# A change to a kernel

A Trainium2 kernel in raw Bass. Each change is traced through the code before it is run; then its result is given, and at the end why.

## The inputs

The reference program's inputs, by name, type and shape:

~~~text
x: float32 [16, 256, 256]
ctx_1024: float32 [16, 256, 256]
mask_BxS2_bk1: bool [16, 256]
g_xattn: float32 [1]
g_ffn: float32 [1]
L0_xattn_Wq: float32 [256, 1024]
L0_xattn_Wkv: float32 [256, 2048]
L0_xattn_Wo: float32 [1024, 256]
L0_xattn_bo: float32 [256]
L0_ffn_gate_W: float32 [8, 256]
L0_ffn_gate_b: float32 [8]
L0_ffn_wi_W: float32 [1024, 256]
L0_ffn_wi_b: float32 [1024]
L0_ffn_wo_W: float32 [256, 1024]
L0_ffn_wo_b: float32 [256]
L0_ffn_lora_A: float32 [8, 4, 256]
L0_ffn_lora_B: float32 [8, 1024, 4]
~~~

## The kernel

This version passes the check below. Parts that the changes do not touch are left out, as marked.

~~~python
import concourse.bass as bass
from concourse import mybir
from contextlib import ExitStack
def gated_cross_attention_and_lora_ffn(nc, x, ctxT, mask, g_xattn, g_ffn, Wq, Wkv, Wo, bo, gateA, gate_b,
                                       wiT, wi_b, woT, wo_b, loraB, out):
    F32, F32R, U8 = mybir.dt.float32, mybir.dt.float32r, mybir.dt.uint8
    ALU, ACT, AX = mybir.AluOpType, mybir.ActivationFunctionType, mybir.AxisListType
    B, T, D = x.shape
    M = ctxT.shape[3]
    INNER = Wq.shape[1]
    DH = 64
    H = INNER // DH
    NP = H // 2
    NG = NP // 2
    KC = D // 128
    JC = M // 128
    IT = T // 128
    F = wiT.shape[1]
    FC = F // 128
    E, ER = gate_b.shape[1], loraB.shape[0]
    R = ER // E
    GA = E + ER
    SCALE = DH ** -0.5
    LO_BOUND, HI_BOUND = 0.006737947, 148.41316
    EPS = 1e-5
    with ExitStack() as ctx:
        def sb(name, shape, dt=F32):
            return ctx.enter_context(nc.sbuf_tensor(name, shape, dt))
        def pair_of(name, shape):
            return sb(name + "_hi", shape, F32R), sb(name + "_lo", shape, F32R)
        wq = pair_of("wq", [128, KC, INNER])
        wk = pair_of("wk", [128, KC, INNER])
        wv = pair_of("wv", [128, KC, INNER])
        wo = pair_of("wo", [128, NP, D])
        wi = pair_of("wi", [128, KC, F])
# ... lines 36 to 42 stand in the diff
        lo_rows = sb("lo_rows", [128, 1])
        gates = sb("gates", [128, 2])
        tgate = sb("tgate", [128, 2])
        bo_row = sb("bo_row", [128, D])
        fb_row = sb("fb_row", [128, D])
        gb_row = sb("gb_row", [128, E])
        mask_u8 = sb("mask_u8", [128, B * JC], U8)
        bound = sb("bound", [128, B * JC])
        bound_b = sb("bound_b", [128, 2, JC])
        x_in = sb("x_in", [128, IT, D])
        stats = sb("stats", [128, IT, 6])
        moments = sb("moments", [128, IT, 2])
        var_eps = sb("var_eps", [128, IT])
        rstd = sb("rstd", [128, IT])
        xT = pair_of("xT", [128, KC, T])
        c_in = sb("c_in", [128, KC, M])
# ... lines 59 to 67 stand in the diff
        stats2 = sb("stats2", [128, IT, 6])
        moments2 = sb("moments2", [128, IT, 2])
# ... lines 70 to 76 stand in the diff
        ranked = sb("ranked", [128, IT, E])
        first = sb("first", [128, IT])
        chosen = sb("chosen", [128, IT, E])
        down = sb("down", [128, IT, ER])
        down_s = sb("down_s", [128, IT, 128], F32R)
        downT = sb("downT", [128, T], F32R)
        inter = pair_of("inter", [128, FC, T])
        s_ps = [ctx.enter_context(nc.psum_tensor(f"s_ps{i}", [128, 2, JC, T], F32)) for i in range(2)]
        o_ps = [ctx.enter_context(nc.psum_tensor(f"o_ps{i}", [128, 2, T], F32)) for i in range(2)]
        g_ps = [ctx.enter_context(nc.psum_tensor(f"g_ps{i}", [128, 512], F32)) for i in range(2)]
        per, sems = {}, {}
        def event(name, n, dma=False):
            sems[name] = ctx.enter_context(nc.semaphore(name))
            per[name] = (n, 16 if dma else 1)
            return sems[name]
        x_loaded = event("x_loaded", 1, True)
        ctx_loaded = event("ctx_loaded", 1, True)
        res_loaded = event("res_loaded", 1, True)
        y_stored = event("y_stored", 1, True)
# ... lines 96 to 100 left out
        pv_mm = event("pv_mm", NP)
# ... lines 102 to 104 left out
        downT_mm = event("downT_mm", 1)
        up_mm = event("up_mm", 4)
# ... lines 107 to 116 stand in the diff
        downT_ready = event("downT_ready", 1)
        inter_hi = event("inter_hi", 4)
        q_lo = event("q_lo", NG)
        k_lo = event("k_lo", NG)
        bound_set = event("bound_set", 1)
        stats_done = event("stats_done", 2)
        moments_done = event("moments_done", 2)
        var_ready = event("var_ready", 1)
# ... lines 125 to 132 stand in the diff
        moments2_done = event("moments2_done", 2)
        var2_ready = event("var2_ready", 1)
        x2_normed = event("x2_normed", 1)
        x2T_lo = event("x2T_lo", 1)
        pick = event("pick", 8)
        down_ready = event("down_ready", 1)
        inter_lo = event("inter_lo", 4)
        y_ready = event("y_ready", IT)
        rstd_ready = event("rstd_ready", 1)
        rstd2_ready = event("rstd2_ready", 1)
# ... lines 143 to 151 stand in the diff
        w_lo = ctx.enter_context(nc.semaphore("w_lo"))
        pool_const = ctx.enter_context(nc.semaphore("pool_const"))
        dve_const = ctx.enter_context(nc.semaphore("dve_const"))
        act_const = ctx.enter_context(nc.semaphore("act_const"))
        def wait(eng, sem, b, k=0):
            n, unit = per_of(sem)
            value = b * (n * unit) + (k + 1) * unit
            if isinstance(b, int) and value <= 0:
                return
            eng.wait_ge(sem, value)
        def per_of(sem):
            for name, s in sems.items():
                if s is sem:
                    return per[name]
# ... lines 166 to 233 stand in the diff
                    .then_inc(x_loaded, 16)
            def load_ctx(b):
                wait(sp, ctx_lo, b, -1)
                sp.dma_start(c_in[:, :, :], ctxT[bass.ds(b, 1), :, :, :].rearrange("a p k m -> p (a k) m")) \
                    .then_inc(ctx_loaded, 16)
            def load_residual(b):
                wait(sp, y_ready, b, -1)
                sp.dma_start(x2[:, :, :], x[bass.ds(b, 1), :, :].rearrange("a (i p) d -> p (a i) d", p=128)) \
                    .then_inc(res_loaded, 16)
            def store(b):
                wait(sp, y_ready, b, IT - 1)
                sp.dma_start(out[bass.ds(b, 1), :, :].rearrange("a (i p) d -> p (a i) d", p=128), x2n[:, :, :]) \
                    .then_inc(y_stored, 16)
            def iteration(t):
                who = who_runs(t)
                if "n" in who:
                    load_x(seq(t, "n"))
                    load_ctx(seq(t, "n"))
                if "c" in who:
# ... lines 253 to 262 stand in the diff
            sp.dma_start(bo_row[:, :], bo[0:1, :].to_broadcast([128, D])).then_inc(small_loaded, 16)
# ... lines 264 to 281 stand in the diff
                iteration(t)
            iteration(B - 1)
            iteration(B)
# ... lines 285 to 303 stand in the diff
                wait(pool, ready, b)
                pool.tensor_tensor(out_[:, :], var[:, :], neg_half[:, :], ALU.pow).then_inc(done, 1)
            def split_o(b, g):
                wait(pool, wo_mm, b, -1)
                wait(pool, o_hi, b, g)
                s = 2 * (g % 2)
# ... lines 310 to 336 stand in the diff
            with pool.Fori(2, B - 1) as t:
# ... lines 338 to 341 left out
        def _(act):
            def evac(out_, in_, done, func=ACT.Copy):
# ... lines 344 to 367 stand in the diff
                elif what == "k":
                    wait(act, k_mm, s, k)
                    wait(act, s_mm, s, 2 * k - 3)
                    evac(kT[0][:, k % 2, :, :], src.rearrange("p (a t) -> p a t", a=2), k_hi)
                elif what == "v":
# ... lines 373 to 387 stand in the diff
                    evac(downT[:, :], src[:, 0:T], downT_ready)
                elif what == "up":
                    wait(act, up_mm, s, k)
                    wait(act, y_mm, s, -1)
                    evac(inter[0][:, 2 * k:2 * k + 2, :], src.rearrange("p (f t) -> p f t", f=2), inter_hi, ACT.Relu)
            def split_ctx(b):
                wait(act, ctx_loaded, b)
# ... lines 395 to 432 stand in the diff
            with act.Fori(2, B - 1) as t:
# ... lines 434 to 437 left out
        def _(pe):
            def three(out_, lhs, rhs, cut_l, cut_r, start, stop):
                pe.matmul(out_, cut_l(lhs[0]), cut_r(rhs[0]), start=start, stop=False)
                pe.matmul(out_, cut_l(lhs[0]), cut_r(rhs[1]), start=False, stop=False)
                return pe.matmul(out_, cut_l(lhs[1]), cut_r(rhs[0]), start=False, stop=stop)
            def scores(b, p):
                wait(pe, exp_done, b, p - 2)
                wait(pe, q_lo, b, p // 2)
                wait(pe, k_lo, b, p // 2)
                slot, a = p // 2 % 2, p % 2
                ps = s_ps[p % 2]
                for j in range(JC):
                    for part, (l, r) in enumerate(((0, 0), (0, 1), (1, 0))):
                        for h in range(2):
                            rows = slice(64 * h, 64 * h + 64)
                            last = pe.matmul(ps[:, h, j, :], kT[l][rows, slot, a, 128 * j:128 * j + 128],
# ... lines 454 to 475 stand in the diff
                            last = three(ps[:, T * a:T * a + T], wq, xT, lambda w: w[:, c, cols],
                                         lambda w: w[:, c, :], c == 0, c == KC - 1)
# ... lines 478 to 483 stand in the diff
                            last = three(ps[:, M * a:M * a + M], wk, cT, lambda w: w[:, c, cols],
                                         lambda w: w[:, c, :], c == 0, c == KC - 1)
                    last.then_inc(k_mm, 1)
# ... lines 487 to 492 stand in the diff
                    last.then_inc(v_mm, 1)
                elif what == "xT":
                    wait(pe, x_normed, s)
                    for c in range(KC):
# ... lines 497 to 499 left out
                    last.then_inc(xT_mm, 1)
                elif what == "wo":
                    wait(pe, o_lo, s, NG - 1)
# ... lines 503 to 505 left out
                    last.then_inc(wo_mm, 1)
# ... lines 507 to 525 left out
                elif what == "up":
                    wait(pe, x2T_lo, s)
                    wait(pe, downT_ready, s)
# ... lines 529 to 535 left out
                    last.then_inc(up_mm, 1)
                elif what == "y":
                    wait(pe, inter_lo, s, 3)
                    for f in range(FC):
                        last = three(ps[:, 0:D], inter, wf, lambda w: w[:, f, 128 * k:128 * k + 128],
# ... lines 541 to 564 stand in the diff
            iteration(B - 1)
            iteration(B)
        @block.vector
        def _(dve):
            def sub(out_, in_, hi, done):
                dve.tensor_tensor(out_, in_, as_f32(hi), ALU.subtract).then_inc(done, 1)
            def clip(b, p):
# ... lines 572 to 589 stand in the diff
                    dve.bn_stats(st[:, i, :], src[:, i, :]).then_inc(done, 1)
                wait(dve, done, b, IT - 1)
                dve.tensor_copy(ve[:, 0:1], st[:, IT - 1, 0:1])
                for i in range(IT):
                    dve.bn_aggr(mo[:, i, :], st[:, i, :]).then_inc(mdone, 1)
                wait(dve, mdone, b, IT - 1)
                dve.tensor_scalar(ve[:, :], mo[:, :, 1], EPS, None, ALU.add).then_inc(ready, 1)
            def normalise(dst, src, mo, rs, ready, done, b):
                wait(dve, ready, b)
                for i in range(IT):
                    last = dve.tensor_scalar(dst[:, i, :], src[:, i, :], mo[:, i, 0:1], rs[:, i:i + 1],
                                             ALU.subtract, ALU.mult)
                last.then_inc(done, 1)
            def choose(b, ps):
# ... lines 604 to 613 left out
                dve.tensor_tensor(ranked[:, :, :], ranked[:, :, :], rank[:, :, :], ALU.mult).then_inc(pick, 1)
# ... lines 615 to 624 left out
                last.then_inc(pick, 1)
                wait(dve, pick, b, 6)
                wait(dve, downT_mm, b, -1)
                dve.tensor_copy(down_s[:, :, 2 * ER:3 * ER], down[:, :, :])
# ... lines 629 to 640 stand in the diff
                    wait(dve, k_hi, s, k)
                    sub(kT[1][:, k % 2, :, :], two, kT[0][:, k % 2, :, :], k_lo)
                elif what == "xT":
                    wait(dve, xT_hi, s)
                    sub(xT[1][:, :, :], two, xT[0][:, :, :], xT_lo)
                elif what == "wo":
                    wait(dve, wo_mm, s, k)
# ... lines 648 to 659 stand in the diff
                    wait(dve, inter_hi, s, k)
                    dve.scalar_tensor_tensor(inter[1][:, 2 * k:2 * k + 2, :], two, 0.0,
                                             as_f32(inter[0][:, 2 * k:2 * k + 2, :]), ALU.max,
                                             ALU.subtract).then_inc(inter_lo, 1)
                elif what == "y":
                    wait(dve, y_mm, s, k)
                    wait(dve, x2_biased, s)
                    dve.scalar_tensor_tensor(x2n[:, k, :], src[:, 0:D], tgate[:, 1:2], x2[:, k, :],
                                             ALU.mult, ALU.add).then_inc(y_ready, 1)
# ... lines 669 to 723 stand in the diff
            with dve.Fori(2, B - 1) as t:
# ... lines 725 to 727 left out
def kernel(**inputs):
# ... lines 729 to 733 left out
    B, M, D = a["ctx_1024"].shape
    E, R, _ = a["L0_ffn_lora_A"].shape
    F = a["L0_ffn_wi_W"].shape[0]
    feeds = {
# ... lines 738 to 748 left out
        "wiT": a["L0_ffn_wi_W"].T,
        "wi_b": a["L0_ffn_wi_b"].reshape(1, -1),
        "woT": a["L0_ffn_wo_W"].T,
# ... lines 752 to 758 stand in the diff
        arrays[f"in_{name}"] = value
        args.append(nc.dram_tensor(f"in_{name}", value.shape, _mybir.dt.from_np(value.dtype),
                                   kind="ExternalInput").ap())
    out = nc.dram_tensor("out_y", a["x"].shape, _mybir.dt.float32, kind="ExternalOutput").ap()
# ... lines 763 to 765 left out
~~~

## The check

Each version is built for the chip and then run in the instruction-level simulator with its race detector on. The run must end, and the outputs must be finite and agree with the reference within bounds. A version can fail by a data race, a semaphore race, a deadlock, NaN or inf, wrong values, a read of memory that it has not written, or a refusal by the build. The simulator fills memory that was never written with NaN and refuses most reads of bytes that still belong to an earlier tile. The race detector takes semaphore waits and drains, with what follows from them, as order. Queue order serves between TensorE's matmuls and transposes, except in the row-tile case below; on another engine it does not order a compute instruction's write after an earlier compute instruction's read, whatever the distance. It also counts as data races, when nothing orders them, two engines on one PSUM bank and 32-partition quadrant, reads included; two matmuls from different row tiles of one tiling mode into one bank and quadrant; and two Pool instructions in which different Q7 cores both read or both write the same 16 partitions, the cores being counted from each operand's start partition. A wait on an engine's compute instruction covers its earlier compute instructions. Most reads of SBUF or PSUM bytes last written under another tensor's name are refused, padding included.

## Change 1, to the kernel above

~~~diff
--- before.py
+++ after.py
@@ -36,7 +36,6 @@
         wf = pair_of("wf", [128, FC, D])
         lora_w = sb("lora_w", [128, F], F32R)
         gate_w = sb("gate_w", [128, KC, GA])
-        stage = sb("stage", [128, 1024])
         ident = sb("ident", [128, 128])
         neg_half = sb("neg_half", [128, IT])
         rank = sb("rank", [128, IT, E])
@@ -59,9 +58,11 @@
         cT = pair_of("cT", [128, KC, M])
         qT = pair_of("qT", [128, 2, 2, T])
         kT = pair_of("kT", [128, 2, 2, M])
-        v = sb("v", [128, JC, NP, 3, DH])
-        probs = sb("probs", [128, 2, 2, JC, T])
-        den = sb("den", [128, 2, T])
+        v = pair_of("v", [128, JC, NP, 3, DH])
+        exp_s = sb("exp_s", [128, 2, JC, T])
+        probs = pair_of("probs", [128, 2, 2, JC, T])
+        den_T = sb("den_T", [128, T])
+        den_inv = sb("den_inv", [128, T // 32])
         o_raw = sb("o_raw", [128, 4, T])
         oT = pair_of("oT", [128, NP, T])
         x2 = sb("x2", [128, IT, D])
@@ -70,7 +71,7 @@
         var_eps2 = sb("var_eps2", [128, IT])
         rstd2 = sb("rstd2", [128, IT])
         x2n = sb("x2n", [128, IT, D])
-        x2T_full = sb("x2T_full", [128, KC, T])
+        x2T_full = x2n[:, :, :]
         x2T = pair_of("x2T", [128, KC, T])
         logits = sb("logits", [128, IT, E])
         top = sb("top", [128, IT])
@@ -107,10 +108,11 @@
         y_mm = event("y_mm", IT)
         q_hi = event("q_hi", NG)
         k_hi = event("k_hi", NG)
-        v_ready = event("v_ready", 4)
+        v_hi = event("v_hi", 4)
         xT_hi = event("xT_hi", 1)
         ctx_hi = event("ctx_hi", 1)
         exp_done = event("exp_done", NP)
+        probs_hi = event("probs_hi", NP)
         den_copied = event("den_copied", NP)
         o_hi = event("o_hi", NG)
         x2T_hi = event("x2T_hi", 1)
@@ -125,8 +127,12 @@
         x_normed = event("x_normed", 1)
         xT_lo = event("xT_lo", 1)
         ctx_lo = event("ctx_lo", 1)
-        probs_ready = event("probs_ready", NP)
-        den_inv = event("den_inv", NP)
+        v_lo = event("v_lo", 4)
+        clipped = event("clipped", NP)
+        probs_lo = event("probs_lo", NP)
+        den_turned = event("den_turned", NP)
+        inverted = event("inverted", NP)
+        inv_spread = event("inv_spread", NP)
         o_normed = event("o_normed", NP)
         x2_ready = event("x2_ready", IT)
         stats2_done = event("stats2_done", 2)
@@ -143,9 +149,7 @@
         res_biased = event("res_biased", 1)
         x2_biased = event("x2_biased", 1)
         o_lo = event("o_lo", NG)
-        w_loaded = [ctx.enter_context(nc.semaphore(f"w_loaded{i}")) for i in range(2)]
-        early_loaded = ctx.enter_context(nc.semaphore("early_loaded"))
-        late_loaded = ctx.enter_context(nc.semaphore("late_loaded"))
+        w_loaded = [ctx.enter_context(nc.semaphore(f"w_loaded{i}")) for i in range(4)]
         small_loaded = ctx.enter_context(nc.semaphore("small_loaded"))
         lora_loaded = ctx.enter_context(nc.semaphore("lora_loaded"))
         w_hi = ctx.enter_context(nc.semaphore("w_hi"))
@@ -166,68 +170,84 @@
             raise KeyError
         def as_f32(ap):
             return ap.bitcast(F32)
-        UNITS = [
-            [("k", "b", 1, k_lo), ("v", "b", 2, v_ready)],
-            [("q", "b", 2, q_lo), ("wo", "c", 0, x2_ready)],
-            [("k", "b", 2, k_lo), ("wo", "c", 1, x2_ready)],
-            [("q", "b", 3, q_lo), ("v", "b", 3, v_ready), ("x2T", "c", 0, x2T_hi), ("gate", "c", 0, down_ready)],
-            [("k", "b", 3, k_lo), ("downT", "c", 0, downT_ready), ("up", "c", 0, inter_lo),
-             ("up", "c", 1, inter_lo), ("xT", "n", 0, xT_lo)],
-            [("q", "n", 0, q_lo), ("up", "c", 2, inter_lo), ("up", "c", 3, inter_lo)],
-            [("k", "n", 0, k_lo), ("v", "n", 0, v_ready), ("y", "c", 0, y_ready)],
-            [("y", "c", 1, y_ready), ("q", "n", 1, q_lo), ("v", "n", 1, v_ready)],
+        SCHEDULE = [
+            [("scores", "b", 1), ("clip", "b", 1), ("o_parts", "c", 3), ("k", "b", 1), ("probs_hi", "b", 1),
+             ("probs_lo", "b", 1), ("residual", "c", 0), ("v", "b", 2), ("apply", "b", 0), ("den", "b", 0),
+             ("norm", "b", 0)],
+            [("scores", "b", 2), ("clip", "b", 2), ("q", "b", 2), ("probs_hi", "b", 2), ("probs_lo", "b", 2),
+             ("wo", "c", 0), ("x_stats", "n", 0), ("apply", "b", 1), ("den", "b", 1), ("norm", "b", 1)],
+            [("scores", "b", 3), ("clip", "b", 3), ("k", "b", 2), ("probs_hi", "b", 3), ("probs_lo", "b", 3),
+             ("wo", "c", 1), ("x2_stats", "c", 0), ("apply", "b", 2), ("den", "b", 2), ("norm", "b", 2)],
+            [("scores", "b", 4), ("clip", "b", 4), ("q", "b", 3), ("probs_hi", "b", 4), ("probs_lo", "b", 4),
+             ("x2_norm", "c", 0), ("v", "b", 3), ("x_norm", "n", 0), ("x2_bias", "c", 0), ("apply", "b", 3),
+             ("den", "b", 3), ("x2T", "c", 0), ("norm", "b", 3), ("o_parts", "b", 0)],
+            [("scores", "b", 5), ("clip", "b", 5), ("k", "b", 3), ("probs_hi", "b", 5), ("gate", "c", 0),
+             ("probs_lo", "b", 5), ("xT", "n", 0), ("ctx", "n", 0), ("apply", "b", 4), ("den", "b", 4),
+             ("norm", "b", 4), ("o_parts", "b", 1)],
+            [("scores", "b", 6), ("clip", "b", 6), ("downT", "c", 0), ("q", "n", 0), ("probs_hi", "b", 6),
+             ("probs_lo", "b", 6), ("up", "c", 0), ("apply", "b", 5), ("den", "b", 5), ("up", "c", 1),
+             ("norm", "b", 5)],
+            [("scores", "b", 7), ("clip", "b", 7), ("up", "c", 2), ("probs_hi", "b", 7), ("probs_lo", "b", 7),
+             ("k", "n", 0), ("v", "n", 0), ("apply", "b", 6), ("den", "b", 6), ("up", "c", 3),
+             ("norm", "b", 6), ("o_parts", "b", 2)],
+            [("scores", "n", 0), ("clip", "n", 0), ("y", "c", 0), ("probs_hi", "n", 0), ("probs_lo", "n", 0),
+             ("q", "n", 1), ("v", "n", 1), ("apply", "b", 7), ("den", "b", 7), ("y", "c", 1),
+             ("norm", "b", 7)],
         ]
-        bank_of, order = {}, []
-        for step in UNITS:
-            for u in step:
-                bank_of[u[0], u[1], u[2]] = len(order) % 2
-                order.append(u)
-        assert len(order) % 2 == 0 and len(UNITS) == NP
+        FREES = {"q": q_lo, "k": k_lo, "v": v_lo, "xT": xT_lo, "wo": x2_ready, "x2T": x2T_hi,
+                 "gate": down_ready, "downT": downT_ready, "up": inter_lo, "y": y_ready}
+        order = [u for step in SCHEDULE for u in step if u[0] in FREES]
+        bank_of = {u: i % 2 for i, u in enumerate(order)}
+        assert len(order) % 2 == 0
         def bank(what, who, k):
             return g_ps[bank_of[what, who, k]]
+        def as_two(ps):
+            return ps.rearrange("p (a n) -> p a n", a=2)
         def who_runs(t):
             if not isinstance(t, int):
                 return "bcn"
             return ("b" if 0 <= t < B else "") + ("c" if 0 <= t - 1 < B else "") + ("n" if 0 <= t + 1 < B else "")
         def seq(t, who):
             return {"b": t, "c": t - 1, "n": t + 1}[who]
-        def units(t, p):
-            return [u for u in UNITS[p] if u[1] in who_runs(t)]
+        def parts(t):
+            return [(what, who, seq(t, who), k) for step in SCHEDULE for what, who, k in step
+                    if who in who_runs(t)]
         def wait_bank(pe, t, unit):
             at = order.index(unit)
-            here = [u for u in order[:at] if u[1] in who_runs(t) and bank_of[u[:3]] == bank_of[unit[:3]]]
+            here = [u for u in order[:at] if u[1] in who_runs(t) and bank_of[u] == bank_of[unit]]
             if here:
-                u = here[-1]
-                wait(pe, u[3], seq(t, u[1]), u[2])
-                return
-            if isinstance(t, int) and t <= -1:
-                return
-            before = who_runs(t - 1)
-            u = [u for u in order if u[1] in before and bank_of[u[:3]] == bank_of[unit[:3]]][-1]
-            wait(pe, u[3], seq(t - 1, u[1]), u[2])
-        EARLY = [wq, wk, wv]
-        early_stage = [flat.rearrange("p (k n) -> p k n", k=KC) for flat in
-                       (probs[:, :, :, :, :].rearrange("p a h j t -> p (a h j t)"),
-                        v[:, :, :, :, :].rearrange("p j a b d -> p (j a b d)")[:, 0:KC * INNER])]
-        early_src = [Wq.rearrange("(k p) n -> p k n", p=128), Wkv[:, 0:INNER].rearrange("(k p) n -> p k n", p=128),
-                     Wkv[:, INNER:2 * INNER].rearrange("(k p) n -> p k n", p=128)]
-        wo_src = Wo.rearrange("(c p) n -> p c n", p=128)
-        wi_src = wiT.rearrange("(k p) n -> p k n", p=128)
-        wf_src = woT.rearrange("(c p) n -> p c n", p=128)
-        LATE = []
-        for w, src in ((wo, wo_src), (wi, wi_src), (wf, wf_src)):
-            half = w[0].shape[1] // 2
-            for i in range(2):
-                LATE.append((w, src, slice(i * half, (i + 1) * half), w[0].shape[2]))
-        NE = len(EARLY)
-        def stage_view(n):
-            width = LATE[n][3]
-            return stage[:, :].rearrange("p (c n) -> p c n", n=width)
+                what, who, k = here[-1]
+                wait(pe, FREES[what], seq(t, who), k)
+            elif not (isinstance(t, int) and t < 0):
+                what, who, k = [u for u in order if u[1] in who_runs(t - 1) and bank_of[u] == bank_of[unit]][-1]
+                wait(pe, FREES[what], seq(t - 1, who), k)
+        flat = {name: buf.rearrange(pat) for name, buf, pat in (
+            ("exp_s", exp_s[:, :, :, :], "p h j t -> p (h j t)"), ("o_raw", o_raw[:, :, :], "p a t -> p (a t)"),
+            ("x2", x2[:, :, :], "p i d -> p (i d)"), ("x2n", x2n[:, :, :], "p i d -> p (i d)"))}
+        EARLY = [(w, src, k) for w, src in ((wq, Wq), (wk, Wkv[:, 0:INNER]), (wv, Wkv[:, INNER:2 * INNER]))
+                 for k in range(KC)]
+        LATE = [(w, src, i) for w, src in ((wo, Wo), (wi, wiT), (wf, woT)) for i in range(4)]
+        NE, NL, NB = len(EARLY), len(LATE), F // 512
+        def early_piece(n):
+            w, src, k = EARLY[n]
+            buf = flat["exp_s" if n % 2 == 0 else "o_raw"]
+            return n % 2, buf, src[128 * k:128 * k + 128, :], [part[:, k, :] for part in w]
+        def late_piece(n):
+            w, src, i = LATE[n]
+            width = w[0].shape[2]
+            chunks = w[0].shape[1]
+            buf = flat["x2" if n % 2 == 0 else "x2n"]
+            if width < 512:
+                n_c = 512 // width
+                return (2 + n % 2, buf.rearrange("p (c n) -> p c n", c=n_c),
+                        src.rearrange("(c p) n -> p c n", p=128)[:, n_c * i:n_c * i + n_c, :],
+                        [part[:, n_c * i:n_c * i + n_c, :] for part in w])
+            c, h = divmod(i, 4 // chunks)
+            return (2 + n % 2, buf, src[128 * c:128 * c + 128, 512 * h:512 * h + 512],
+                    [part[:, c, 512 * h:512 * h + 512] for part in w])
         block = ctx.enter_context(nc.Block())
         @block.sync
         def _(sp):
-            def early(n):
-                sp.dma_start(early_stage[n % 2], early_src[n]).then_inc(w_loaded[n % 2], 16)
             def load_x(b):
                 wait(sp, xT_mm, b, -1)
                 sp.dma_start(x_in[:, :, :], x[bass.ds(b, 1), :, :].rearrange("a (i p) d -> p (a i) d", p=128)) \
@@ -253,10 +273,13 @@
                     store(seq(t, "c"))
                 if "b" in who:
                     load_residual(seq(t, "b"))
+            def load(piece):
+                k, buf, src, _ = piece
+                sp.dma_start(buf, src).then_inc(w_loaded[k], 16)
             load_x(0)
+            for n in range(2):
+                load(early_piece(n))
             load_ctx(0)
-            early(0)
-            early(1)
             sp.dma_start(gates[:, 0:1], g_xattn[0:1, :].to_broadcast([128, 1])).then_inc(small_loaded, 16)
             sp.dma_start(gates[:, 1:2], g_ffn[0:1, :].to_broadcast([128, 1])).then_inc(small_loaded, 16)
             sp.dma_start(mask_u8[:, :], mask).then_inc(small_loaded, 16)
@@ -264,18 +287,21 @@
             sp.dma_start(fb_row[:, :], wo_b[0:1, :].to_broadcast([128, D])).then_inc(small_loaded, 16)
             sp.dma_start(gb_row[:, :], gate_b[0:1, :].to_broadcast([128, E])).then_inc(small_loaded, 16)
             sp.dma_start(gate_w[:, :, :], gateA.rearrange("(k p) n -> p k n", p=128)).then_inc(small_loaded, 16)
-            sp.wait_ge(w_lo, 1)
-            early(2)
-            sp.wait_ge(pool_const, 1)
-            for q in range(3):
-                sp.dma_start(stage[ER * q:ER * q + ER, :], loraB).then_inc(lora_loaded, 16)
-            sp.dma_start(stage[96:98, :], wi_b[0:1, :].to_broadcast([2, F])).then_inc(lora_loaded, 16)
+            for n in range(2, NE):
+                sp.wait_ge(w_lo, n - 1)
+                load(early_piece(n))
+            sp.wait_ge(pool_const, NB)
+            for n in range(NB):
+                buf, cols = flat["x2" if n % 2 == 0 else "x2n"], slice(512 * n, 512 * n + 512)
+                for q in range(3):
+                    sp.dma_start(buf[ER * q:ER * q + ER, :], loraB[:, cols]).then_inc(lora_loaded, 16)
+                sp.dma_start(buf[96:98, :], wi_b[0:1, cols].to_broadcast([2, 512])).then_inc(lora_loaded, 16)
             load_x(1)
             load_ctx(1)
-            for n in range(len(LATE)):
-                _, src, part, _ = LATE[n]
+            for n in range(NL):
                 sp.wait_ge(w_lo, NE + 1 + n)
-                sp.dma_start(stage_view(n), src[:, part, :]).then_inc(late_loaded, 16)
+                load(late_piece(n))
+            sp.wait_ge(w_lo, NE + NB + NL)
             load_residual(0)
             iteration(1)
             with sp.Fori(2, B - 1) as t:
@@ -285,19 +311,21 @@
             wait(sp, y_stored, B - 1)
         @block.gpsimd
         def _(pool):
-            pool.memset(stage[:, :], 0.0).then_inc(pool_const, 1)
+            pool.memset(x2[96:128, :, :], 0.0).then_inc(pool_const, 1)
+            pool.memset(x2n[96:128, :, :], 0.0).then_inc(pool_const, 1)
+            pool.wait_ge(pool_const, 2)
             pool.memset(ident[:, :], 0.0).then_inc(pool_const, 1)
             pool.memset(lo_rows[:, :], 0.0).then_inc(pool_const, 1)
             pool.memset(neg_half[:, :], -0.5).then_inc(pool_const, 1)
             for e in range(E):
                 last = pool.memset(rank[:, :, e:e + 1], float(E - e))
             last.then_inc(pool_const, 1)
-            pool.wait_ge(pool_const, 5)
+            pool.wait_ge(pool_const, 6)
             pool.affine_select(out=ident[:, :], in_=ident[:, :], compare_op=ALU.not_equal, fill=1.0,
                                base=0, pattern=[[-1, 128]], channel_multiplier=1).then_inc(pool_const, 1)
-            pool.wait_ge(pool_const, 6)
+            pool.wait_ge(pool_const, 7)
             pool.memset(lo_rows[2 * ER:3 * ER, :], -1.0).then_inc(pool_const, 1)
-            pool.wait_ge(pool_const, 7)
+            pool.wait_ge(pool_const, 8)
             pool.affine_select(out=lo_rows[:, :], in_=lo_rows[:, :], compare_op=ALU.not_equal, fill=-1.0,
                                base=-97, pattern=[[0, 1]], channel_multiplier=1).then_inc(pool_const, 1)
             def rstd_of(out_, var, ready, done, b):
@@ -310,27 +338,22 @@
                 pool.tensor_tensor(oT[1][:, 2 * g:2 * g + 2, :], o_raw[:, s:s + 2, :],
                                    as_f32(oT[0][:, 2 * g:2 * g + 2, :]), ALU.subtract).then_inc(o_lo, 1)
             def iteration(t):
-                who = who_runs(t)
-                b, c, n = (seq(t, w) for w in "bcn")
-                if "c" in who:
-                    split_o(c, NG - 1)
-                    wait(pool, res_loaded, c)
-                    pool.tensor_tensor(x2[:, :, :], x2[:, :, :],
-                                       bo_row[:, None, :].to_broadcast([128, IT, D]), ALU.add).then_inc(res_biased, 1)
-                if "n" in who:
-                    rstd_of(rstd, var_eps, var_ready, rstd_ready, n)
-                if "c" in who:
-                    rstd_of(rstd2, var_eps2, var2_ready, rstd2_ready, c)
-                if "b" in who:
-                    split_o(b, 0)
-                if "c" in who:
-                    wait(pool, x2_normed, c)
-                    pool.tensor_tensor(x2[:, :, :], x2[:, :, :],
-                                       fb_row[:, None, :].to_broadcast([128, IT, D]), ALU.add).then_inc(x2_biased, 1)
-                if "b" in who:
-                    split_o(b, 1)
-                    split_o(b, 2)
-            pool.wait_ge(dve_const, 4)
+                for what, _, s, k in parts(t):
+                    if what == "o_parts":
+                        split_o(s, k)
+                    elif what == "residual":
+                        wait(pool, res_loaded, s)
+                        pool.tensor_tensor(x2[:, :, :], x2[:, :, :], bo_row[:, None, :].to_broadcast([128, IT, D]),
+                                           ALU.add).then_inc(res_biased, 1)
+                    elif what == "x_stats":
+                        rstd_of(rstd, var_eps, var_ready, rstd_ready, s)
+                    elif what == "x2_stats":
+                        rstd_of(rstd2, var_eps2, var2_ready, rstd2_ready, s)
+                    elif what == "x2_bias":
+                        wait(pool, x2_normed, s)
+                        pool.tensor_tensor(x2[:, :, :], x2[:, :, :], fb_row[:, None, :].to_broadcast([128, IT, D]),
+                                           ALU.add).then_inc(x2_biased, 1)
+            pool.wait_ge(dve_const, 6)
             iteration(-1)
             iteration(0)
             iteration(1)
@@ -344,24 +367,35 @@
                 act.activation(out_, in_, func).then_inc(done, 1)
             def exps(b, p):
                 wait(act, s_mm, b, p)
-                wait(act, pv_mm, b, p - 2)
-                act.activation(probs[:, p % 2, :, :, :], s_ps[p % 2][:, :, :, :], ACT.Exp, scale=SCALE) \
+                wait(act, probs_lo, b, p - 1)
+                act.activation(exp_s[:, :, :, :], s_ps[p % 2][:, :, :, :], ACT.Exp, scale=SCALE) \
                     .then_inc(exp_done, 1)
             def copy_den(b, p):
                 wait(act, pv_mm, b, p)
-                wait(act, o_normed, b, p - 2)
-                act.activation(den[0:64, p % 2, :], o_ps[p % 2][64:128, 0, :], ACT.Copy)
-                act.activation(den[64:128, p % 2, :], o_ps[p % 2][0:64, 1, :], ACT.Copy).then_inc(den_copied, 1)
+                wait(act, o_lo, b, p // 2 - 2)
+                slot = p % 4
+                act.activation(o_raw[0:64, slot, :], o_ps[p % 2][64:128, 0, :], ACT.Copy)
+                act.activation(o_raw[64:128, slot, :], o_ps[p % 2][0:64, 1, :], ACT.Copy).then_inc(den_copied, 1)
             def split_o(b, g):
                 wait(act, wo_mm, b, -1)
                 wait(act, o_normed, b, 2 * g + 1)
                 s = 2 * (g % 2)
                 evac(oT[0][:, 2 * g:2 * g + 2, :], o_raw[:, s:s + 2, :], o_hi)
-            def unit(t, u):
-                what, who, k, _ = u
-                s = seq(t, who)
-                src = bank(what, who, k)[:, :]
-                if what == "q":
+            def part(what, who, s, k):
+                src = bank(what, who, k)[:, :] if what in FREES else None
+                if what == "scores":
+                    exps(s, k)
+                elif what == "probs_hi":
+                    wait(act, clipped, s, k)
+                    wait(act, pv_mm, s, k - 2)
+                    evac(probs[0][:, k % 2, :, :, :], exp_s[:, :, :, :], probs_hi)
+                elif what == "den":
+                    copy_den(s, k)
+                elif what == "o_parts":
+                    split_o(s, k)
+                elif what == "ctx":
+                    split_ctx(s)
+                elif what == "q":
                     wait(act, q_mm, s, k)
                     wait(act, s_mm, s, 2 * k - 3)
                     evac(qT[0][:, k % 2, :, :], src.rearrange("p (a t) -> p a t", a=2), q_hi)
@@ -373,15 +407,15 @@
                     half, j = divmod(k, 2)
                     wait(act, v_mm, s, k)
                     wait(act, pv_mm, s, NP // 2 * (half + 1) - 1 - NP)
-                    evac(v[:, j, 4 * half:4 * half + 4, 0:3:2, :],
-                         src.rearrange("p (a b d) -> p a b d", b=2, d=DH), v_ready)
+                    evac(v[0][:, j, 4 * half:4 * half + 4, 0:3:2, :],
+                         src.rearrange("p (a b d) -> p a b d", b=2, d=DH), v_hi)
                 elif what == "xT":
                     wait(act, xT_mm, s)
                     wait(act, q_mm, s, -1)
                     evac(xT[0][:, :, :], src.rearrange("p (k t) -> p k t", k=KC), xT_hi)
                 elif what == "x2T":
                     wait(act, x2T_mm, s)
-                    act.activation(x2T_full[:, :, :], src.rearrange("p (k t) -> p k t", k=KC), ACT.Copy)
+                    act.activation(x2T_full, src.rearrange("p (k t) -> p k t", k=KC), ACT.Copy)
                     evac(x2T[0][:, :, :], src.rearrange("p (k t) -> p k t", k=KC), x2T_hi)
                 elif what == "downT":
                     wait(act, downT_mm, s)
@@ -395,38 +429,24 @@
                 wait(act, k_mm, b, -1)
                 wait(act, v_mm, b, -1)
                 evac(cT[0][:, :, :], c_in[:, :, :], ctx_hi)
-            def late_weight(n):
-                act.wait_ge(late_loaded, 16 * (n + 1))
-                w, _, part, _ = LATE[n]
-                evac(w[0][:, part, :], stage_view(n), w_hi)
+            def split_piece(piece, n_th):
+                k, buf, _, (hi, _) = piece
+                act.wait_ge(w_loaded[k], 16 * n_th)
+                evac(hi, buf, w_hi)
             def iteration(t):
-                who = who_runs(t)
-                b, c, n = (seq(t, w) for w in "bcn")
-                for p in range(NP):
-                    if p + 1 < NP:
-                        if "b" in who:
-                            exps(b, p + 1)
-                    elif "n" in who:
-                        exps(n, 0)
-                    if p == 0 and "c" in who:
-                        split_o(c, NG - 1)
-                    for u in units(t, p):
-                        unit(t, u)
-                    if p == 4 and "n" in who:
-                        split_ctx(n)
-                    if "b" in who:
-                        copy_den(b, p)
-                        if p in (3, 4, 6):
-                            split_o(b, {3: 0, 4: 1, 6: 2}[p])
-                    if isinstance(t, int) and t == 0 and p < len(LATE):
-                        late_weight(p)
+                at = 0
+                for what, who, s, k in parts(t):
+                    part(what, who, s, k)
+                    if isinstance(t, int) and t == 0 and what in ("probs_hi", "den") and at < NL:
+                        split_piece(late_piece(at), at // 2 + 1)
+                        at += 1
+            for n in range(NE):
+                split_piece(early_piece(n), n // 2 + 1)
             act.wait_ge(small_loaded, 16 * 7)
             act.activation(tgate[:, :], gates[:, :], ACT.Tanh).then_inc(act_const, 1)
-            for i in range(NE):
-                act.wait_ge(w_loaded[i % 2], 16 * (i // 2 + 1))
-                evac(EARLY[i][0][:, :, :], early_stage[i % 2], w_hi)
-            act.wait_ge(lora_loaded, 16 * 4)
-            evac(lora_w[:, :], stage[:, :], w_hi)
+            act.wait_ge(lora_loaded, 16 * 4 * NB)
+            for n in range(NB):
+                evac(lora_w[:, 512 * n:512 * n + 512], flat["x2" if n % 2 == 0 else "x2n"], w_hi)
             iteration(-1)
             iteration(0)
             iteration(1)
@@ -454,22 +474,22 @@
                                              qT[r][rows, slot, a, :], start=(part == 0), stop=(part == 2))
                 last.then_inc(s_mm, 1)
             def apply(b, p):
-                wait(pe, probs_ready, b, p)
+                wait(pe, probs_lo, b, p)
                 wait(pe, o_normed, b, p - 2)
-                wait(pe, v_ready, b, 1 + 2 * (p // (NP // 2)))
-                for h2 in range(2):
+                wait(pe, v_lo, b, 1 + 2 * (p // (NP // 2)))
+                for h in range(2):
                     for j in range(JC):
-                        blocks = v[:, j, p, h2:h2 + 2, :].rearrange("k a d -> k (a d)")
-                        last = pe.matmul(o_ps[p % 2][:, h2, :], blocks, probs[:, p % 2, h2, j, :],
-                                         start=(j == 0), stop=(j == JC - 1))
+                        last = three(o_ps[p % 2][:, h, :], v, probs,
+                                     lambda w: w[:, j, p, h:h + 2, :].rearrange("k a d -> k (a d)"),
+                                     lambda w: w[:, p % 2, h, j, :], j == 0, j == JC - 1)
                 last.then_inc(pv_mm, 1)
-            def unit(t, u):
-                what, who, k, _ = u
-                s = seq(t, who)
+            def unit(t, what, who, s, k):
                 ps = bank(what, who, k)
-                wait_bank(pe, t, u)
+                wait_bank(pe, t, (what, who, k))
                 if what == "q":
                     wait(pe, xT_lo, s)
+                    if isinstance(s, int) and s == 0:
+                        pe.wait_ge(w_lo, KC)
                     for a in range(2):
                         cols = slice(128 * (2 * k + a), 128 * (2 * k + a) + 128)
                         for c in range(KC):
@@ -478,6 +498,8 @@
                     last.then_inc(q_mm, 1)
                 elif what == "k":
                     wait(pe, ctx_lo, s)
+                    if isinstance(s, int) and s == 0:
+                        pe.wait_ge(w_lo, 2 * KC)
                     for a in range(2):
                         cols = slice(128 * (2 * k + a), 128 * (2 * k + a) + 128)
                         for c in range(KC):
@@ -487,6 +509,8 @@
                 elif what == "v":
                     half, j = divmod(k, 2)
                     wait(pe, ctx_lo, s)
+                    if isinstance(s, int) and s == 0:
+                        pe.wait_ge(w_lo, 3 * KC)
                     for c in range(KC):
                         last = three(ps[:, :], cT, wv, lambda w: w[:, c, 128 * j:128 * j + 128],
                                      lambda w: w[:, c, 512 * half:512 * half + 512], c == 0, c == KC - 1)
@@ -541,24 +565,18 @@
                                      lambda w: w[:, f, :], f == 0, f == FC - 1)
                     last.then_inc(y_mm, 1)
             def iteration(t):
-                who = who_runs(t)
-                b, c, n = (seq(t, w) for w in "bcn")
-                for p in range(NP):
-                    if p + 1 < NP:
-                        if "b" in who:
-                            scores(b, p + 1)
-                    elif "n" in who:
-                        scores(n, 0)
-                    for u in units(t, p):
-                        unit(t, u)
-                    if "b" in who:
-                        apply(b, p)
-            pe.wait_ge(pool_const, 6)
-            pe.wait_ge(w_lo, NE)
-            pe.wait_ge(dve_const, 5)
+                for what, who, s, k in parts(t):
+                    if what == "scores":
+                        scores(s, k)
+                    elif what == "apply":
+                        apply(s, k)
+                    elif what in FREES:
+                        unit(t, what, who, s, k)
+            pe.wait_ge(pool_const, 7)
             iteration(-1)
+            pe.wait_ge(dve_const, 6)
             iteration(0)
-            pe.wait_ge(w_lo, NE + 1 + len(LATE))
+            pe.wait_ge(w_lo, NE + NB + NL)
             iteration(1)
             with pe.Fori(2, B - 1) as t:
                 iteration(t)
@@ -572,18 +590,21 @@
                 wait(dve, exp_done, b, p)
                 wait(dve, bound_set, b)
                 for j in range(JC):
-                    pr = probs[:, p % 2, :, j, :]
-                    last = dve.tensor_scalar(pr, pr, bound_b[:, 0, j:j + 1], LO_BOUND, ALU.min, ALU.max)
-                last.then_inc(probs_ready, 1)
+                    e = exp_s[:, :, j, :]
+                    last = dve.tensor_scalar(e, e, bound_b[:, 0, j:j + 1], LO_BOUND, ALU.min, ALU.max)
+                last.then_inc(clipped, 1)
             def norm_o(b, p):
+                slot = p % 4
                 wait(dve, den_copied, b, p)
-                dve.reciprocal(den[:, p % 2, :], den[:, p % 2, :]).then_inc(den_inv, 1)
-                wait(dve, den_inv, b, p)
-                g = p // 2
-                wait(dve, o_lo, b, g - 2)
-                slot = 2 * (g % 2) + p % 2
-                dve.tensor_tensor(o_raw[0:64, slot, :], o_ps[p % 2][0:64, 0, :], den[0:64, p % 2, :], ALU.mult)
-                dve.tensor_tensor(o_raw[64:128, slot, :], o_ps[p % 2][64:128, 1, :], den[64:128, p % 2, :],
+                dve.transpose(den_T[:, :], o_raw[:, slot, :]).then_inc(den_turned, 1)
+                wait(dve, den_turned, b, p)
+                dve.reciprocal(den_inv[:, :], den_T[:, 0:T:32]).then_inc(inverted, 1)
+                wait(dve, inverted, b, p)
+                dve.transpose(o_raw[:, slot, :].rearrange("p (a b) -> p a b", b=32),
+                              den_inv[:, :, None].to_broadcast([128, T // 32, 32])).then_inc(inv_spread, 1)
+                wait(dve, inv_spread, b, p)
+                dve.tensor_tensor(o_raw[0:64, slot, :], o_ps[p % 2][0:64, 0, :], o_raw[0:64, slot, :], ALU.mult)
+                dve.tensor_tensor(o_raw[64:128, slot, :], o_ps[p % 2][64:128, 1, :], o_raw[64:128, slot, :],
                                   ALU.mult).then_inc(o_normed, 1)
             def layer_stats(src, st, mo, ve, done, mdone, ready, b):
                 for i in range(IT):
@@ -629,12 +650,39 @@
                 dve.tensor_copy(down_s[:, :, 0:ER], down[:, :, :]).then_inc(pick, 1)
                 wait(dve, pick, b, 7)
                 sub(down_s[:, :, ER:2 * ER], down[:, :, :], down_s[:, :, 0:ER], down_ready)
-            def unit(t, u):
-                what, who, k, _ = u
-                s = seq(t, who)
-                src = bank(what, who, k)[:, :]
-                two = src.rearrange("p (a t) -> p a t", a=2)
-                if what == "q":
+            def part(what, who, s, k):
+                src = bank(what, who, k)[:, :] if what in FREES else None
+                two = as_two(src) if what in FREES else None
+                if what == "clip":
+                    if k == 0:
+                        wait(dve, clipped, s, -1)
+                        dve.tensor_copy(bound_b[:, 0, :], bound[:, bass.ds(s * JC, JC)]).then_inc(bound_set, 1)
+                    clip(s, k)
+                elif what == "probs_lo":
+                    wait(dve, probs_hi, s, k)
+                    sub(probs[1][:, k % 2, :, :, :], exp_s[:, :, :, :], probs[0][:, k % 2, :, :, :], probs_lo)
+                elif what == "norm":
+                    norm_o(s, k)
+                elif what == "x_stats":
+                    wait(dve, x_loaded, s)
+                    layer_stats(x_in, stats, moments, var_eps, stats_done, moments_done, var_ready, s)
+                elif what == "x2_stats":
+                    wait(dve, x2_ready, s, IT - 1)
+                    layer_stats(x2, stats2, moments2, var_eps2, stats2_done, moments2_done, var2_ready, s)
+                elif what == "x_norm":
+                    normalise(x_in, x_in, moments, rstd, rstd_ready, x_normed, s)
+                elif what == "x2_norm":
+                    wait(dve, y_stored, s, -1)
+                    normalise(x2n, x2, moments2, rstd2, rstd2_ready, x2_normed, s)
+                elif what == "ctx":
+                    split_ctx(s)
+                elif what == "v":
+                    half, j = divmod(k, 2)
+                    wait(dve, v_hi, s, k)
+                    cols = slice(4 * half, 4 * half + 4)
+                    sub(v[1][:, j, cols, 0:3:2, :], src.rearrange("p (a b d) -> p a b d", b=2, d=DH),
+                        v[0][:, j, cols, 0:3:2, :], v_lo)
+                elif what == "q":
                     wait(dve, q_hi, s, k)
                     sub(qT[1][:, k % 2, :, :], two, qT[0][:, k % 2, :, :], q_lo)
                 elif what == "k":
@@ -648,12 +696,9 @@
                     wait(dve, res_biased, s)
                     dve.scalar_tensor_tensor(x2[:, k, :], src[:, 0:D], tgate[:, 0:1], x2[:, k, :],
                                              ALU.mult, ALU.add).then_inc(x2_ready, 1)
-                    if k == IT - 1:
-                        wait(dve, x2_ready, s, k)
-                        layer_stats(x2, stats2, moments2, var_eps2, stats2_done, moments2_done, var2_ready, s)
                 elif what == "x2T":
                     wait(dve, x2T_hi, s)
-                    sub(x2T[1][:, :, :], x2T_full[:, :, :], x2T[0][:, :, :], x2T_lo)
+                    sub(x2T[1][:, :, :], x2T_full, x2T[0][:, :, :], x2T_lo)
                 elif what == "gate":
                     choose(s, src)
                 elif what == "up":
@@ -669,55 +714,35 @@
             def split_ctx(b):
                 wait(dve, ctx_hi, b)
                 sub(cT[1][:, :, :], c_in[:, :, :], cT[0][:, :, :], ctx_lo)
-            def late_weight(n):
-                dve.wait_ge(w_hi, NE + 2 + n)
-                w, _, part, _ = LATE[n]
-                sub(w[1][:, part, :], stage_view(n), w[0][:, part, :], w_lo)
+            def split_piece(piece, n):
+                _, buf, _, (hi, lo) = piece
+                dve.wait_ge(w_hi, n)
+                sub(lo, buf, hi, w_lo)
             def iteration(t):
-                who = who_runs(t)
-                b, c, n = (seq(t, w) for w in "bcn")
-                for p in range(NP):
-                    if p == NP - 1 and "n" in who:
-                        wait(dve, probs_ready, n, -1)
-                        dve.tensor_copy(bound_b[:, 0, :], bound[:, bass.ds(n * JC, JC)]).then_inc(bound_set, 1)
-                    if p + 1 < NP:
-                        if "b" in who:
-                            clip(b, p + 1)
-                    elif "n" in who:
-                        clip(n, 0)
-                    if p == 1 and "n" in who:
-                        wait(dve, x_loaded, n)
-                        layer_stats(x_in, stats, moments, var_eps, stats_done, moments_done, var_ready, n)
-                    if p == 3 and "c" in who:
-                        wait(dve, y_stored, c, -1)
-                        normalise(x2n, x2, moments2, rstd2, rstd2_ready, x2_normed, c)
-                    if p == 3 and "n" in who:
-                        normalise(x_in, x_in, moments, rstd, rstd_ready, x_normed, n)
-                    for u in units(t, p):
-                        unit(t, u)
-                    if p == 4 and "n" in who:
-                        split_ctx(n)
-                    if "b" in who:
-                        norm_o(b, p)
-                    if isinstance(t, int) and t == 0 and p < len(LATE):
-                        late_weight(p)
+                at = 0
+                for what, who, s, k in parts(t):
+                    part(what, who, s, k)
+                    if isinstance(t, int) and t == 0 and what in ("probs_lo", "norm") and at < NL:
+                        split_piece(late_piece(at), NE + NB + at + 1)
+                        at += 1
             dve.wait_ge(small_loaded, 16 * 7)
             dve.tensor_scalar(bound[:, :], mask_u8[:, :], HI_BOUND - LO_BOUND, LO_BOUND, ALU.mult, ALU.add) \
                 .then_inc(dve_const, 1)
             dve.memset(as_f32(down_s[:, :, 96:98]), 1.0)
             dve.memset(as_f32(down_s[:, :, 98:128]), 0.0).then_inc(dve_const, 1)
+            dve.memset(as_f32(v[0][:, :, :, 1, :]), 1.0).then_inc(dve_const, 1)
+            dve.memset(as_f32(v[1][:, :, :, 1, :]), 0.0).then_inc(dve_const, 1)
+            for n in range(NE):
+                split_piece(early_piece(n), n + 1)
             dve.wait_ge(act_const, 1)
             dve.tensor_scalar(bo_row[:, :], bo_row[:, :], tgate[:, 0:1], None, ALU.mult).then_inc(dve_const, 1)
             dve.tensor_scalar(fb_row[:, :], fb_row[:, :], tgate[:, 1:2], None, ALU.mult).then_inc(dve_const, 1)
-            for i in range(NE):
-                dve.wait_ge(w_hi, i + 1)
-                sub(EARLY[i][1][:, :, :], early_stage[i % 2], EARLY[i][0][:, :, :], w_lo)
-            dve.wait_ge(w_lo, 2)
-            dve.memset(v[:, :, :, 1, :], 1.0).then_inc(dve_const, 1)
-            dve.wait_ge(w_hi, NE + 1)
-            dve.wait_ge(pool_const, 8)
-            dve.scalar_tensor_tensor(lora_w[:, :], as_f32(lora_w[:, :]), lo_rows[:, 0:1], stage[:, :],
-                                     ALU.mult, ALU.add).then_inc(w_lo, 1)
+            dve.wait_ge(pool_const, 9)
+            for n in range(NB):
+                dve.wait_ge(w_hi, NE + n + 1)
+                cols = slice(512 * n, 512 * n + 512)
+                dve.scalar_tensor_tensor(lora_w[:, cols], as_f32(lora_w[:, cols]), lo_rows[:, 0:1],
+                                         flat["x2" if n % 2 == 0 else "x2n"], ALU.mult, ALU.add).then_inc(w_lo, 1)
             iteration(-1)
             iteration(0)
             iteration(1)
@@ -752,7 +777,7 @@
         "wo_b": a["L0_ffn_wo_b"].reshape(1, -1),
         "loraB": a["L0_ffn_lora_B"].transpose(0, 2, 1).reshape(E * R, F),
     }
-    nc = _bacc.Bacc("TRN2", target_bir_lowering=False, num_devices=1)
+    nc = _bacc.Bacc("TRN2", target_bir_lowering=False, num_devices=1, dynamic_dma_scratch_size=512)
     arrays, args = {}, []
     for name, value in feeds.items():
         value = _np.ascontiguousarray(value)
~~~

### Trace

1. Hunks in order.
- Buffers: `stage` and `den` go. `v` and `probs` become hi/lo pairs. `exp_s`, `den_T` and `den_inv` are new, and `x2T_full` becomes a view of `x2n`.
- Events: `v_hi`, `v_lo`, `clipped`, `probs_hi`, `probs_lo`, `den_turned`, `inverted`, `inv_spread` replace older ones. `w_loaded` grows to four.
- `SCHEDULE`, `FREES`, `bank_of` and `wait_bank` are rebuilt. Weights load in pieces through `exp_s`, `o_raw`, `x2`, `x2n`.
- SP load order changes. Pool memsets and constant counts change, and Pool follows `parts`.
- ACT gets new `exps`, `copy_den`, `probs_hi` and splits. PE uses `three` in `apply`. DVE gets new clip, lo parts and denominator inversion.
- `dynamic_dma_scratch_size=512` is added.

2. Shapes: NP=8, INNER=1024, T=M=D=256, IT=KC=JC=2, F=1024, ER=32. Does SBUF hold it? Small tensors are rounded to 32 bytes here, with E=4 and B=8 as a guess.
- Six weight pairs 98304; `lora_w` 4096; `gate_w` 288; `ident` 512; small constants, rows and masks 2368: 105568.
- `x_in` and its statistics 2208, `xT` 4096, `c_in` 2048, `cT` 4096, `qT` and `kT` 16384: 134400.
- `v` 24576, `exp_s` 4096, `probs` 16384, `den_T` and `den_inv` 1056, `o_raw` 4096, `oT` 16384: 200992.
- `x2` 2048, statistics 160, `x2n` 2048, `x2T` 4096, routing 160, `down` 256, `down_s` 1024, `downT` 1024, `inter` 16384: 228192.

The Trainium skill's SBUF page gives 224 KiB less the DMA scratch. With 512 bytes of scratch that is about 228,700, so about 500 remain. B adds only about 10 bytes per batch. It fits unless B is large. Every printed DMA is issued from SP, which the DMA page classes as HWDGE, so the SWDGE rings are not used by it.

3. Early pieces: n=0..5 alternate `exp_s` and `o_raw`. SP waits `w_lo >= n - 1`; for n=2 that is 1, piece 0 finished by DVE after ACT's `w_hi`. ACT waits 16, 16, 32, 32, 48, 48 on the two semaphores. Could ACT's first `exps` overwrite piece 4 while DVE reads it? `exps` waits `s_mm`, whose PE side waited `q_lo`, a DVE increment issued after all early splits. Ordered.

4. Startup cycle? DVE needs `small_loaded` 112, all seven issued before SP's first `w_lo` wait. DVE waits `act_const` only after its six splits, and ACT sets it after its six. No cycle.

5. Constants: two memsets give `pool_const` 2, four more give 6, then 7, 8, 9. SP waits 2, PE 7 for `ident`, DVE 9 for `lo_rows`. `dve_const`: bound 1, `down_s` 2, both `v` memsets 3 and 4, `bo_row` 5, `fb_row` 6; Pool and PE wait 6. PE omits it before `iteration(-1)`, which has no `apply` and no `up`. Counts agree.

6. LoRA: rows 0..95 and 96..97 arrive by DMA over a buffer whose rows 96..127 were zeroed under the same names. Eight DMAs make 128, equal to `16 * 4 * NB`. `w_hi` becomes 7, 8 and `w_lo` 7, 8. No unwritten row is read.

7. Late pieces: `iteration(0)` offers 16 places on ACT (`probs_hi`, `den`) and 16 on DVE (`probs_lo`, `norm`); 12 are used. Piece 0 needs `w_lo` 7, piece 1 needs 8, piece 2 needs 9 (piece 0 done), piece 11 needs 18 (piece 9 done). Final `w_lo` is 20 = 6+2+12, awaited by SP before `load_residual(0)` and by PE before `iteration(1)`. For `wo`, `n_c`=2 covers chunks 0..7; for `wi`, `divmod(i, 2)` covers both chunks and halves. ACT and DVE place piece k at corresponding points, so neither waits on something behind it.

8. Banks: `order` has 24 units, even. Reuse waits on `v_lo` after both ACT and DVE have read. At t=0 the earlier set is "n", which has both banks (`q` 1 at index 21, `v` 1 at 22). At t=-1 the first unit skips the wait. At t=B the earlier set is "bc". All resolve.

9. Exponent path: `exps(b, p)` waits `probs_lo` p-1, so DVE has read `exp_s`; ACT's own read precedes `probs_hi`, which DVE waited for. `probs_hi` k waits `pv_mm` k-2; for the next batch k=0 the value is 8n-1, `apply` 6, issued in step 6 before step 7. DVE's lo write inherits that wait. `bound_b` is rewritten after `clipped` (s,-1), all eight clips.

10. `v`: `v` n 0 waits `pv_mm` 8n-4, `apply` 3, the last user of blocks 0..3; `v` b 2 waits the previous batch's end. `apply` 4 in step 4 needs `v_lo` k=3, from step 3. Slot 1 holds 1.0 in hi and 0.0 in lo, so both denominators sum hi and lo probabilities. The `v_lo` operands have three free dimensions (4, 2, 64).

11. Denominator: `copy_den` b 4 waits `o_lo` 0, whose `o_parts` ended step 3; b 6 needs `o_lo` 1 from step 4; b 2 needs the previous group 3 from step 0. Does the double transpose give correct values? Rows within 64 carry equal sums, so `den_T[32q+i, 32a+j]` = den[32a+i]. The strided reciprocal keeps one value per block, and the broadcast transpose writes inv[32a+i] at column 32a+i of every row. The vector page's 32×32 block transpose is what this needs. Each step waits for the one before, which also covers overwriting `o_raw`, `den_T` and `den_inv`. The final multiply takes one PSUM input. The Trainium skill does not say whether a stepless source is refused in the transpose.

12. `x2T_full` over `x2n`: both are [128,2,256]. ACT writes after `x2T_mm`, when the PE transposes have read it. DVE's `y` write waits `y_mm`, behind `up`, which waited `x2T_lo` and `downT_ready`; the gate matmul comes earlier on that chain. `store` follows `y_ready`, and `normalise` waits `y_stored`. The gate's reading lines are left out.

13. Queue orders: steps 3 to 7 list PE, ACT and DVE parts from one table. `scores` 6 needs `q` 3 (step 3) and `k` 3 (step 4); `scores` n 0 needs `q` 0 (step 5) and `k` 0 (step 6). `split_o` waits `wo_mm` of the previous batch, complete in step 2. Pool's order `x2_stats`, `x2_bias`, `o_parts` comes from the same table that DVE follows. No cycle appears.

14. No fault was found. The riskiest new accesses are the in-place inversion in `o_raw`, closed by `wait(dve, inv_spread, b, p)`, and the `x2n` alias, closed by `wait(act, x2T_mm, s)`. Remaining doubt lies in the space margin of about 500 bytes and the broadcast transpose operand. The forecast is a pass.

Verdict before the run: it passes the check (chance of passing: 80 in 100).

### Result

The version passed the check.

## Why change 1 passed

A near version failed with a data race:

~~~text
RaceCondition: Serialization hazard (Pool instruction with Q7 core 0 writing SBUF partitions 96-111 then Pool instruction with Q7 core 6 writing SBUF partitions 96-111): the earlier instruction is Pool instruction #6 and engine Pool is only synchronized with Pool instructions through #4 when the current instruction issues; two Q7 cores both reading, or both writing, the same 16 SBUF partitions at the same time can corrupt data and hang the Pool engine (seen on trn2 hardware). Make the Pool engine wait for the earlier instruction's completion before it issues the current one.
Earlier instruction:
[cut]
~~~

From that version to this one:

~~~diff
--- before.py
+++ after.py
@@ -314,4 +314,5 @@
             pool.memset(x2[96:128, :, :], 0.0).then_inc(pool_const, 1)
             pool.memset(x2n[96:128, :, :], 0.0).then_inc(pool_const, 1)
+            pool.wait_ge(pool_const, 2)
             pool.memset(ident[:, :], 0.0).then_inc(pool_const, 1)
             pool.memset(lo_rows[:, :], 0.0).then_inc(pool_const, 1)
@@ -732,9 +733,9 @@
             dve.memset(as_f32(v[0][:, :, :, 1, :]), 1.0).then_inc(dve_const, 1)
             dve.memset(as_f32(v[1][:, :, :, 1, :]), 0.0).then_inc(dve_const, 1)
+            for n in range(NE):
+                split_piece(early_piece(n), n + 1)
             dve.wait_ge(act_const, 1)
             dve.tensor_scalar(bo_row[:, :], bo_row[:, :], tgate[:, 0:1], None, ALU.mult).then_inc(dve_const, 1)
             dve.tensor_scalar(fb_row[:, :], fb_row[:, :], tgate[:, 1:2], None, ALU.mult).then_inc(dve_const, 1)
-            for n in range(NE):
-                split_piece(early_piece(n), n + 1)
             dve.wait_ge(pool_const, 9)
             for n in range(NB):
~~~

The easiest place to break is Pool's opening. `pool.memset(x2[96:128, :, :], 0.0)` and the same memset of `x2n` start at partition 96, so Q7 core 0 writes 96-111 and core 1 writes 112-127. The memset of `ident[:, :]` starts at 0, so there core 6 writes 96-111.

`pool.wait_ge(pool_const, 2)` lets it issue only after both earlier memsets have finished. The near version lacked that line. Its message names core 0, then core 6, both writing 96-111; the pair is likely the `x2n` memset and a full-height memset such as `ident`. The rule, counting cores from each operand's start partition, comes from the check and the message. The later `lo_rows[2 * ER:3 * ER, :]` memset starts at 64 and stands between waits for 7 and 8.

The near version also placed DVE's `dve.wait_ge(act_const, 1)` before its early splits. By the code, SP needs `w_lo` 1 from DVE to load piece 2, ACT needs piece 2 before the Tanh that raises `act_const`, and DVE waits for `act_const`: a cycle, not run, since the race was reported. Here the splits come first and break it.

The trace in hindsight. Step 4 decided half of the case: it checked that DVE waits `act_const` "only after its six splits", the order the near version lacked. The trace missed the other half. Step 5 added up the `pool_const` values but never assigned Q7 cores to the memsets starting at 96 and 0, so the line that closes the race went unnamed, and step 14 ranked other accesses as riskiest. Step 2 rested on guessed E=4 and B=8, where the inputs give E=8 and B=16, and step 12 on left-out gate lines. The pass settles, for the build and simulator, the space margin and the broadcast source of the transpose; it settles nothing about the chip.

To carry over. When a change adds Pool compute instructions on a partition slice, count the Q7 cores from each operand's start partition and look for a wait before a neighbour that reaches the same 16 partitions through another core. When one-time loads recycle buffers in pieces, check that no engine waits for a later flag before doing its part in freeing them.
